# A change to a kernel

A Trainium2 kernel in raw Bass. Each change is traced through the code before it is run; then its result is given, and at the end why.

## The inputs

From the reference program:

~~~python
kernel_name = 'mk_gnn_preln_d1_gnn_r8_f63f50'
~~~

The reference program's inputs, by name, type and shape:

~~~text
x: float32 [12500, 64]
src: int32 [400000]
dst: int32 [400000]
edge_attr_3: float32 [400000, 3]
L0_gnn_W_node: float32 [3, 64, 64]
L0_gnn_W_e1: float32 [3, 3, 64]
L0_gnn_b_e1: float32 [3, 64]
L0_gnn_W_e2: float32 [3, 64, 64]
L0_gnn_b_e2: float32 [3, 64]
L0_gnn_Wa1: float32 [3, 131, 64]
L0_gnn_ba1: float32 [3, 64]
L0_gnn_Wa2: float32 [3, 64, 1]
L0_gnn_ba2: float32 [3, 1]
L0_gnn_bias: float32 [3, 64]
L0_gnn_ln_g: float32 [3, 64]
L0_gnn_ln_b: float32 [3, 64]
~~~

## The kernel

This version passes the check below. Parts that the changes do not touch are left out, as marked.

~~~python
from contextlib import ExitStack
import numpy as np
import concourse.bass as bass
from concourse import mybir
F32 = mybir.dt.float32
BF16 = mybir.dt.bfloat16
I32 = mybir.dt.int32
I16 = mybir.dt.int16
ALU = mybir.AluOpType
ACT = mybir.ActivationFunctionType
AX = mybir.AxisListType
P = 128
TILES = 5
EDGES = P * TILES
WIN = 32
WIN_BITS = 5
PARTS = 3
PICK = PARTS * WIN
TERMS = 6
SLOTS = 4
AHEAD = SLOTS - 1
PAIR = 2
GB = 7
LB = 2
STRIDE = 12
SLACK = 8
LATE = 16384
EPS = 1e-5
START = SLOTS
NUMBERS = 6
PREP = 12
BEYOND_STEPS = 9
def gnn_kernel(nc, x, src_t, dst_t, dst, eattr_t, w_node, w_node_t, w_e1, b_e1, w_e2, b_e2,
               wa1, ba1, wa2, ba2, bias, ln_g, ln_b, ident, ones, window_row, part_mask, ones_bf, first_node, out):
    N, C = x.shape
    L = w_node.shape[0]
    E = dst.shape[0]
    S = E // EDGES
    ROUNDS = S // SLOTS
    T = E // P
    BLOCKS = -(-N // P)
    GROUPS = BLOCKS // GB
    LGROUPS = BLOCKS // LB
    ROWS = LB * P
    LATEST = latest(S, N)
    LOOPED = len(looped(S, N))
    NPAD = BLOCKS * P
    FULL = N // P
    REST = N - FULL * P
    assert S * EDGES == E and S == ROUNDS * SLOTS + 1 and S % 5 == 0 and GROUPS * GB == BLOCKS
    assert GROUPS % 2 == 0 and BLOCKS % LB == 0 and ROUNDS * SLOTS % STRIDE == 0 and N + LATE < 1 << 15
    assert REST > 0 and WIN == 1 << WIN_BITS
    SP_ROWS = S // 5
    COPIES = S + AHEAD
    AFTER = list(range(LOOPED, LGROUPS))
    TURNS = [LGROUPS - len(AFTER) // 2, len(AFTER) // 2]
# ... lines 57 to 70 stand in the diff
        ps = lambda name, shape: ctx.enter_context(nc.psum_tensor(name, shape, F32))
        sem = lambda name: ctx.enter_context(nc.semaphore(name))
        dram = lambda name, shape, dt=F32: nc.dram_tensor(name, shape, dt, kind="Internal").ap()
        table = dram("gather_table", [2 * NPAD, 2 * C])
        ptable = dram("p_table", [L * NPAD, PARTS, C], BF16)
        attr_d = dram("attr_parts", [PARTS, A * E], BF16)
        rel_d = dram("dst_minus_base", [S, EDGES], I16)
        number_d = dram("supertile_numbers", [NUMBERS, S])
        acc = sb("acc", [P, ACC])
        h = sb("h", [P, BLOCKS, C])
        src_all = sb("src_all", [P, T + AHEAD * TILES], I32)
        rel_all = sb("rel_all", [P, T])
        base_i = sb("base_i", [1, S], I32)
        start_i = sb("start_i", [1, S], I32)
        start_off = sb("start_off", [P, S])
        more_i = sb("more_i", [1, S], I32)
        first_i = sb("first_i", [1, S], I32)
        total_i = sb("total_i", [1, 1], I32)
        idn = sb("idn", [P, P])
        iota_w = sb("iota_w", [P, WIN])
        pidx = sb("pidx", [P, 1])
        eps_c = sb("eps_c", [P, 1])
        wn = sb("wn", [C + 1, L, 3 * C])
        wnt = sb("wnt", [C, L, C])
        wab = sb("wab", [C, L, 2 * C])
        mask = sb("mask", [P, PARTS])
        wraw = sb("wraw", [P, L, 2 * C])
        wlow = sb("wlow", [P, L, 2 * C])
        wpart = sb("wpart", [P, PARTS, L, 2 * C], BF16)
        wsel = sb("wsel", [P, 2, L, 2 * C])
        wrow = sb("wrow", [P, L, 2 * C], BF16)
        wo = sb("wo", [P, L, C])
        every = sb("every", [P, L, 4 * C + 3])
        ba2_all = sb("ba2_all", [P, L])
# ... lines 105 to 107 left out
        msg = [msg_all[:, k * MSG:(k + 1) * MSG].rearrange("p (j f) -> p j f", j=TILES)
# ... lines 109 to 126 left out
        hT = sb("hT", [C + 1, 2, GB * P])
        tabs = sb("tabs", [P, 2, GB, 3 * C])
        plow = sb("plow", [P, GB, C])
        pparts = sb("pparts", [P, 2, GB, PARTS, C], BF16)
        accs = sb("accs", [P, 2, ROWS])
        o1 = sb("o1", [P, GB, C])
        o2 = sb("o2", [P, GB, C])
        st = sb("st", [P, 4, GB])
# ... lines 135 to 137 left out
        zeros = sb("zeros", [P, ROWS])
        xg = sb("xg", [P, 2, LB, C])
        zr_ps = ps("zr_ps", [P, 4, 512])
        out_ps = ps("out_ps", [P, 2, 512])
# ... lines 142 to 148 stand in the diff
        s_base_r = sem("base_read")
        s_prep = sem("dst_tables_ready")
        s_ln0 = sem("first_ln_step")
        s_ln0v = sem("first_variance_ready")
        s_ln0r = sem("first_root_ready")
        s_w = sem("weights_landed")
        s_comp = sem("composite_product_ready")
        s_wn = sem("composite_weights_ready")
        s_zero = sem("acc_zeroed")
# ... lines 158 to 166 left out
        s_we = sem("edge_weights_step")
# ... lines 168 to 171 left out
        s_gat = [sem(f"gathered{k}") for k in range(SLOTS)]
        s_ld = [sem(f"edge_pair_loads_landed{p}") for p in range(SLOTS // PAIR)]
# ... lines 174 to 198 left out
        s_lht = sem("new_hT_ready")
        s_ltp = sem("new_table_product_ready")
        s_lt = sem("new_tables_step")
        s_lw = [sem(f"new_tables_written{u}") for u in range(2)]
# ... lines 203 to 218 stand in the diff
            return l * S + s + (START + 1)
        def freed(l, s, ring):
            return l * S + s + (START + 1 - ring)
        def uses(l, i, k):
            return l * (ROUNDS + (k == 0)) + i
        def pair_landed(l, i, k):
            p = k // PAIR
            whole = ROUNDS * PAIR_LOADS + (LOADS if p == 0 else 0)
            alone = isinstance(i, int) and i == ROUNDS
            return l * whole + i * PAIR_LOADS + (LOADS if alone else PAIR_LOADS)
        def mark(eng):
            eng.sem_inc(s_mark, 1)
        def supertiles(eng, stages, nodes=()):
# ... lines 232 to 245 left out
            per = STRIDE // SLOTS
            plain = min(LATEST * per, ROUNDS) if nodes else ROUNDS
            with eng.Fori(1, plain) as i:
                rounds(i, None)
            if nodes and LOOPED:
                with eng.Fori(LATEST, LATEST + LOOPED) as g:
                    for r in range(per):
                        rounds(g * per + r, (g, r))
            for n in range(ROUNDS * SLOTS, last + 1):
                for lag, body in stages:
                    if n - lag < S:
                        body((n - lag) // SLOTS, n - lag, (n - lag) % SLOTS)
            turns = sorted((STRIDE * (e // 2 * 2) + at + e % 2, e, order) for e in range(len(AFTER))
# ... lines 259 to 275 stand in the diff
                        body(n - lag, (n - lag) // 2, (n - lag) % 2)
        def first_transpose_bank(u):
            return (upd_ps, out_ps)[u]
        def group_done(l, q):
# ... lines 280 to 282 left out
        def composite(l):
            return upd_ps[0:C, l // 2, (l % 2) * 2 * C:(l % 2 + 1) * 2 * C]
# ... lines 285 to 292 left out
        def beyond(eng, l, body):
            mark(eng)
            total = eng.value_load(total_i[0:1, 0:1], min_val=0, max_val=S * BLOCKS * (P // WIN))
            with eng.If(total > 0):
                with eng.Fori(0, S) as s:
                    more = eng.value_load(more_i[0:1, bass.ds(s, 1)], min_val=0, max_val=BLOCKS * (P // WIN))
# ... lines 299 to 313 left out
        def dst_flat(): return acc[0:SP_ROWS, 0:5 * EDGES].bitcast(I32)
        def st_rel(): return acc[0:SP_ROWS, 3200:3200 + 5 * EDGES // 2].bitcast(I16)
        def number(r): return acc[0:SP_ROWS, 4800:4800 + NUMBERS * 5].rearrange("p (r n) -> p r n", n=5)[:, r, :]
        def numbers(): return acc[0:SP_ROWS, 4800:4800 + NUMBERS * 5].rearrange("p (r n) -> p r n", n=5)
        def st_base(): return acc[0:SP_ROWS, 4840:4845]
        def st_top(): return acc[0:SP_ROWS, 4845:4850]
        def st_first(): return acc[0:SP_ROWS, 4850:4855]
        def st_next(): return acc[0:SP_ROWS, 4855:4860]
        def off_all(): return acc[:, 5000:5000 + S]
        def number_row(r): return acc[0:1, 5640 + (r - 2) * S:5640 + (r - 1) * S]
        def dst_cols(): return acc[:, 8200:8200 + T].bitcast(I32)
        wa2_c, bias_c, g_c, b_c = (cur[:, n * C:(n + 1) * C] for n in range(4))
        ba2_c, floor_c, row_c = (cur[:, 4 * C + n:4 * C + n + 1] for n in range(3))
        @block.sync
# ... lines 328 to 366 stand in the diff
                sp.wait_ge(s_tw[u], GROUPS * 16 + 32)
            sp.wait_ge(s_prep, PREP)
            with sp.Fori(0, L) as l:
                for u in range(2):
                    sp.wait_ge(s_lp[u], l * TURNS[u] * 16 + 16)
                sp.wait_ge(s_acc, done(l, -1))
                mark(sp)
                attr_rows = attr_d.rearrange("t (a e) -> (t a) e", a=A)
                rel_row = rel_d.rearrange("(o s) n -> o (s n)", o=1)
                def loads(s, k, p_rows, landed):
                    width = len(p_rows) * EDGES
                    ring = slice(k * EDGES, k * EDGES + width)
                    sp.dma_start(rel_ring[:, ring], rel_row[:, bass.ds(s * EDGES, width)].to_broadcast([PICK, width])).then_inc(landed, 16)
                    for n, p_row in enumerate(p_rows):
                        sp.dma_start(right[0:PICK, k + n, 0:C], ptable[bass.ds(p_row, WIN)].rearrange("n t c -> (n t) c")).then_inc(landed, 16)
                    at = PICK
                    for parts in range(PARTS, 0, -1):
                        sp.dma_start(left_ring[at:at + parts * A, ring],
                                     attr_rows[0:parts * A, bass.ds(s * EDGES, width)]).then_inc(landed, 16)
                        at += parts * A
                def window(s, v, c):
                    node = sp.value_load(start_i[0:1, bass.ds(s, 1)], min_val=0, max_val=N + WIN)
                    sp.wait_ge(s_bs, c * BEYOND_STEPS + 1)
# ... lines 390 to 392 left out
                sp.wait_ge(s_bi, l + 1)
                mark(sp)
                round_rows = []
                def step(i, s, k):
# ... lines 397 to 405 left out
                    sp.wait_ge(s_zr, freed(l, s + width - 1, SLOTS))
                    loads(s, k, round_rows[k:k + width], s_ld[k // PAIR])
                supertiles(sp, [(0, step)])
            for u in range(2):
                sp.wait_ge(s_out[u], 16 + 16 * TURNS[u] + (16 if (len(AFTER) - 1) % 2 == u else 0))
        @block.gpsimd
        def _(pool):
            pool.memset(wraw[:, :, :], 0.0)
            pool.memset(wn[:, :, :], 0.0)
            pool.memset(h[:, FULL, :], 0.0).then_inc(s_const, 1)
# ... lines 416 to 423 left out
            pool.iota(iota_w[:, :], pattern=[[1, WIN]], base=0, channel_multiplier=0,
                      allow_small_or_imprecise_dtypes=True).then_inc(s_const, 1)
# ... lines 426 to 429 left out
            def split(out_parts, whole, low, chain, n):
                pool.tensor_copy(out_parts(0), whole).then_inc(chain, 1)
                pool.wait_ge(chain, n + 1)
                pool.tensor_tensor(low, whole, out_parts(0), ALU.subtract).then_inc(chain, 1)
                pool.wait_ge(chain, n + 2)
                mark(pool)
                pool.tensor_copy(out_parts(1), low).then_inc(chain, 1)
                pool.wait_ge(chain, n + 3)
                pool.tensor_tensor(out_parts(2), low, out_parts(1), ALU.subtract).then_inc(chain, 1)
# ... lines 439 to 444 left out
            with pool.Fori(0, SPLITS // 2) as c2:
                for u in range(2):
                    split_chunk(c2 * 2 + u, c2, u)
# ... lines 448 to 455 stand in the diff
                pool.wait_ge(s_tw[u], GROUPS * 16 + 32)
            with pool.Fori(0, L) as l:
                for u in range(2):
                    pool.wait_ge(s_lw[u], l * TURNS[u] * 16 + 16)
                mark(pool)
                def gather(k, landed):
                    for j in range(TILES):
                        pool.indirect_dma_start(
                            out=msg[k][:, j, 0:2 * C], out_offset=None, in_=table,
                            in_offset=bass.IndirectOffsetOnAxis(ap=idx[:, k, j:j + 1], axis=0)).then_inc(landed, 16)
                def window(s, v, c):
                    pool.wait_ge(s_bs, c * BEYOND_STEPS + 2)
                    mark(pool)
                    gather(0, s_bg)
                    pool.wait_ge(s_bg, 16 * TILES)
                    mark(pool)
                    pool.inc_swdge_sem([s_bg], [16 * TILES], mode="sub")
# ... lines 473 to 475 left out
                def step(i, s, k):
                    pool.wait_ge(s_idx, l * COPIES + s + 1)
                    pool.wait_ge(s_sc, freed(l, s, SLOTS))
                    mark(pool)
                    gather(k, s_gat[k])
# ... lines 481 to 491 stand in the diff
                act.dma_start(wraw[rows, :, C:2 * C], w_e1.rearrange("l a c -> a l c")).then_inc(s_in, 16)
            for t in range(PARTS):
# ... lines 494 to 502 stand in the diff
                    (every[:, :, 2 * C:3 * C], ln_g.unsqueeze(0).to_broadcast([P, L, C])),
# ... lines 504 to 517 stand in the diff
            for s_ in (s_as, s_root, s_lhs, s_lht):
                act.sem_inc(s_, 1)
            def first_hT(q, i, u):
                act.wait_ge(s_tr, q + 1)
                act.copy(hT[0:C, u, 0:512], first_transpose_bank(u)[0:C, 0, :])
                act.copy(hT[0:C, u, 512:GB * P], first_transpose_bank(u)[0:C, 1, 0:GB * P - 512]).then_inc(s_ht, 1)
            def first_root(q, i, u):
                act.wait_ge(s_ln0v, q + 1)
                act.activation(st[:, 2, :], st[:, 1, :], ACT.Sqrt, bias=eps_c[:, :], scale=1.0 / C).then_inc(s_ln0r, 1)
            def first_stage(q, i, u):
                act.wait_ge(s_ln0, (q + 1) * LSTEPS + 1)
                act.copy(hs[:, u, :, :], h[:, bass.ds(q * GB, GB), :]).then_inc(s_hs, 1)
            def first_rows(q, i, u):
                act.wait_ge(s_tab, q + 1)
                act.wait_ge(s_tw[u], i * 32 + 32)
                act.copy(tabs[:, u, :, :], tab_view()[:, 0:GB, 0:3 * C]).then_inc(s_tabs, 1)
            def first_store(q, i, u):
                rows = lambda t: t[bass.ds(q * (GB * P), GB * P)].rearrange("(b p) f -> p b f", p=P)
                act.wait_ge(s_pp, q * 4 + 5)
# ... lines 537 to 546 stand in the diff
                act.wait_ge(s_cur, l + 1)
                def index_rows(k, s):
                    return act.activation(idx[:, k, :], src_all[:, bass.ds(s * TILES, TILES)], ACT.Identity,
                                          bias=row_c)
                def window(s, v, c):
# ... lines 552 to 554 left out
                    act.activation(msg[0][:, :, 2 * C:3 * C], r_part(0), ACT.Relu).then_inc(s_bs, 1)
# ... lines 556 to 559 left out
                def lay_out(i, s, k):
                    act.wait_ge(s_zsum, freed(l, s, SLOTS))
# ... lines 562 to 564 left out
                def take_r(i, s, k):
                    act.wait_ge(s_zr, done(l, s))
                    act.wait_ge(s_sc, freed(l, s, SLOTS))
                    act.activation(msg[k][:, :, 2 * C:3 * C], r_part(k % 2), ACT.Relu).then_inc(s_r, 1)
# ... lines 569 to 575 left out
                def stage_acc(q, u, v, s):
                    act.wait_ge(s_acc, done(l, s))
                    act.wait_ge(s_up, group_freed(l, q, u))
                    act.copy(accs[:, u, :], acc_group(q)).then_inc(s_as, 1)
                def load_x(q, u, v, s):
                    with act.If(l > L - 2):
                        act.wait_ge(s_o, q + (1 - u))
                        if isinstance(q, int) and q == LGROUPS - 1:
                            act.dma_start(xg[:, u, 0, :], x[FULL * P - P:FULL * P, :]).then_inc(s_xg[u], 16)
                            act.dma_start(xg[0:REST, u, 1, :], x[FULL * P:N, :]).then_inc(s_xg[u], 16)
                        else:
                            act.dma_start(xg[:, u, :, :], x[bass.ds(q * ROWS, ROWS)].rearrange("(b p) c -> p b c", p=P)).then_inc(s_xg[u], 16)
# ... lines 588 to 591 left out
                def stage_h(q, u, v, s):
                    with act.If(l < L - 1):
                        act.wait_ge(s_ub, (l * LGROUPS + q + 1) * BSTEPS + 1)
                        act.wait_ge(s_ltr, group_freed(l, q, u))
                        act.copy(hs[:, u, 0:LB, :], h_group(q)).then_inc(s_lhs, 1)
                    act.nop()
                def take_hT(q, u, v, s):
                    with act.If(l < L - 1):
                        act.wait_ge(s_ltr, group_done(l, q))
                        act.wait_ge(s_ltp, group_freed(l, q, u))
                        act.copy(hT[0:C, u, 0:ROWS], transpose_bank(u)).then_inc(s_lht, 1)
                    act.nop()
                def store(q, u, v, s):
                    with act.If(l < L - 1):
                        rows = lambda t, row: t[bass.ds(row, ROWS)].rearrange("(b p) f -> p b f", p=P)
                        act.wait_ge(s_lt, (l * LGROUPS + q) * TSTEPS + 2)
                        act.dma_start(rows(table, ((l + 1) & 1) * NPAD + q * ROWS), tabs[:, u, 0:LB, 0:2 * C]).then_inc(s_lw[u], 16)
# ... lines 609 to 613 left out
                    with act.If(l > L - 2):
                        act.wait_ge(s_o, q + 2)
                        if isinstance(q, int) and q == LGROUPS - 1:
                            act.dma_start(out[FULL * P - P:FULL * P, :], tabs[:, u, 0, 0:C]).then_inc(s_out[u], 16)
                            act.dma_start(out[FULL * P:N, :], tabs[0:REST, u, 1, 0:C]).then_inc(s_out[u], 16)
                        else:
                            act.dma_start(out[bass.ds(q * ROWS, ROWS)].rearrange("(b p) c -> p b c", p=P),
                                          tabs[:, u, 0:LB, 0:C]).then_inc(s_out[u], 16)
                    act.nop()
                supertiles(act, [(0, take_r), (1, attention), (0, indices)],
                           [(2, stage_acc), (3, load_x), (5, root), (7, stage_h), (9, take_hT), (11, store)])
        @block.tensor
# ... lines 626 to 635 stand in the diff
            t.then_inc(s_comp, 1)
            pe.wait_ge(s_wn, 1)
            mark(pe)
            def first_transposes(q, i, u):
                pe.wait_ge(s_hs, q + 1)
                mark(pe)
                for j in range(GB):
                    t = pe.transpose(first_transpose_bank(u)[0:C, j // 4, (j % 4) * P:(j % 4 + 1) * P], hs[:, u, j, :], idn[:, :])
                t.then_inc(s_tr, 1)
            def first_product(q, i, u):
                pe.wait_ge(s_ht, q + 1)
                pe.wait_ge(s_tabs, q + 1)
                for j in range(GB):
# ... lines 649 to 652 left out
            pe.wait_ge(s_tabs, GROUPS + 1)
            pe.wait_ge(s_prep, PREP)
            with pe.Fori(0, L) as l:
# ... lines 656 to 691 left out
                def table_product(q, u, v, s):
                    with pe.If(l < L - 1):
                        pe.wait_ge(s_lhs, group_done(l, q))
                        mark(pe)
                        for j in range(LB):
                            t = pe.transpose(transpose_bank(u)[:, j * P:(j + 1) * P], hs[:, u, j, :], idn[:, :])
                        t.then_inc(s_ltr, 1)
                        pe.wait_ge(s_lht, group_done(l, q))
                        for j in range(LB):
                            at = LB * C + j * 3 * C
                            t = pe.matmul(update_bank(u)[:, at:at + 3 * C], hT[:, u, j * P:(j + 1) * P],
                                          wn[:, bass.ds(l, 1), :], start=True, stop=True)
                        t.then_inc(s_ltp, 1)
                    pe.nop()
# ... lines 706 to 746 stand in the diff
                dve.scalar_tensor_tensor(mid, stats[:, 0, :].unsqueeze(2).to_broadcast([P, width, C]), -1.0 / C,
                                         raw, ALU.mult, ALU.add).then_inc(chain, 1)
                dve.wait_ge(chain, n + 2)
                dve.tensor_tensor(sq, mid, mid, ALU.mult).then_inc(chain, 1)
                dve.wait_ge(chain, n + 3)
                return dve.tensor_reduce(stats[:, 1, :], sq, axis=AX.X, op=ALU.add)
            for s_ in (s_ln0, s_pp, s_bs, s_ua, s_ub, s_lt, s_clear, s_o):
                dve.sem_inc(s_, 1)
            for s_ in (s_pick, s_zsum, s_zw, s_log, s_hot, s_ahot, s_acc):
                dve.sem_inc(s_, START)
            for u in range(2):
# ... lines 758 to 772 stand in the diff
                n = q * LSTEPS + 1
                dve.wait_ge(s_ln0r, q + 1)
                dve.reciprocal(st[:, 3, :], st[:, 2, :]).then_inc(s_ln0, 1)
                dve.wait_ge(s_ln0, n + 4)
                dve.scalar_tensor_tensor(h[:, bass.ds(q * GB, GB), :], o2[:, :, :], 0.0,
                                         st[:, 3, :].unsqueeze(2).to_broadcast([P, GB, C]),
                                         ALU.max, ALU.mult).then_inc(s_ln0, 1)
            def p_parts(part, whole, low, chain, n):
# ... lines 781 to 783 left out
                dve.tensor_tensor(low, whole, part(0), ALU.subtract).then_inc(chain, 1)
                dve.wait_ge(chain, n + 2)
                dve.tensor_copy(part(1), low).then_inc(chain, 1)
                dve.wait_ge(chain, n + 3)
                dve.tensor_tensor(part(2), low, part(1), ALU.subtract).then_inc(chain, 1)
# ... lines 789 to 819 stand in the diff
                dve.wait_ge(s_clear, l * LGROUPS + 1)
                dve.wait_ge(s_acc, done(l, -1))
                dve.tensor_copy(cur[:, :], every[:, bass.ds(l, 1), :]).then_inc(s_cur, 1)
                dve.tensor_copy(right[BOTTOM, :, :], wrow[BOTTOM, bass.ds(l, 1), :].to_broadcast([P - PICK, SLOTS, 2 * C])).then_inc(s_wer, 1)
                dve.wait_ge(s_cur, l + 1)
                def window(s, v, c):
                    node = dve.value_load(start_i[0:1, bass.ds(s, 1)], min_val=0, max_val=N + WIN)
                    at = c * BEYOND_STEPS + 1
                    dve.wait_ge(s_bs, at + 1)
                    dve.wait_ge(s_bd, (c + 1) * LOADS)
                    dve.tensor_copy(woff[:, :], start_off[:, bass.ds(s, 1)])
                    dve.drain()
                    with dve.If(v > 0):
                        with dve.Fori(0, v) as _:
                            dve.tensor_scalar(woff[:, :], woff[:, :], float(WIN), None, ALU.add)
                            dve.drain()
# ... lines 836 to 839 left out
                    dve.drain()
                    dve.tensor_tensor(hot[:, 0, :, :], iota_w[:, :].unsqueeze(1).to_broadcast([P, TILES, WIN]),
                                      drel[:, :].unsqueeze(2).to_broadcast([P, TILES, WIN]), ALU.is_equal).then_inc(s_bs, 1)
                    dve.wait_ge(s_bs, at + 4)
                    dve.wait_ge(s_br, c + 1)
                    dve.tensor_tensor(z[:, :, :], z_part(0), msg[0][:, :, 0:C], ALU.add)
                    dve.drain()
                    dve.scalar_tensor_tensor(zw[:, :, :], z[:, :, :], 0.0,
                                             wa2_c.unsqueeze(1).to_broadcast([P, TILES, C]), ALU.max, ALU.mult)
                    dve.drain()
                    dve.tensor_reduce(logit[:, 0, :], zw[:, :, :], axis=AX.X, op=ALU.add).then_inc(s_bs, 1)
                    dve.wait_ge(s_bs, at + 6)
                    dve.tensor_tensor(ahot[:, 0, :, :], hot[:, 0, :, :],
                                      a[:, 0, :].unsqueeze(2).to_broadcast([P, TILES, WIN]), ALU.mult).then_inc(s_bs, 1)
                    dve.wait_ge(s_bs, at + 8)
                    row = nc.s_assert_within(node + v * WIN, 0, N - 1)
                    win = acc[:, bass.ds(row, WIN)]
                    dve.tensor_tensor(win, win, out_ps[:, 0, 0:WIN], ALU.add).then_inc(s_bs, 1)
                beyond(dve, l, window)
                dve.drain().then_inc(s_bi, 1)
                def window_pick(i, s, k):
                    dve.wait_ge(s_ld[k // PAIR], pair_landed(l, i, k))
                    dve.wait_ge(s_zr, freed(l, s, SLOTS))
                    dve.tensor_scalar(left[k][0:PICK, :], rel[k][:, :], pidx[0:PICK, :], None, ALU.is_equal).then_inc(s_pick, 1)
                def z_sum(i, s, k):
                    dve.wait_ge(s_r, done(l, s))
                    dve.wait_ge(s_gat[k], (uses(l, i, k) + 1) * (16 * TILES))
                    dve.wait_ge(s_zw, freed(l, s, 1))
                    dve.tensor_tensor(z[:, :, :], z_part(k % 2), msg[k][:, :, 0:C], ALU.add).then_inc(s_zsum, 1)
# ... lines 869 to 873 left out
                def z_weighted(i, s, k):
                    dve.wait_ge(s_zsum, done(l, s))
                    dve.wait_ge(s_log, freed(l, s, 1))
                    dve.scalar_tensor_tensor(zw[:, :, :], z[:, :, :], 0.0,
                                             wa2_c.unsqueeze(1).to_broadcast([P, TILES, C]),
                                             ALU.max, ALU.mult).then_inc(s_zw, 1)
                def logits(i, s, k):
                    dve.wait_ge(s_zw, done(l, s))
                    dve.wait_ge(s_a, freed(l, s, 2))
                    dve.tensor_reduce(logit[:, k % 2, :], zw[:, :, :], axis=AX.X, op=ALU.add).then_inc(s_log, 1)
                def hot_times_a(i, s, k):
# ... lines 885 to 887 left out
                    dve.tensor_tensor(ahot[:, k % 2, :, :], hot[:, k % 2, :, :],
                                      a[:, k % 2, :].unsqueeze(2).to_broadcast([P, TILES, WIN]), ALU.mult).then_inc(s_ahot, 1)
                def add(i, s, k):
# ... lines 891 to 894 left out
                    dve.tensor_tensor(win, win, out_ps[:, k % 2, 0:WIN], ALU.add).then_inc(s_acc, 1)
                gain = lambda t: t.unsqueeze(1).to_broadcast([P, LB, C])
                def centre(q, u, v, s):
                    dve.wait_ge(s_as, group_done(l, q))
                    dve.tensor_copy(acc_group(q), zeros[:, :]).then_inc(s_clear, 1)
# ... lines 900 to 903 left out
                    dve.tensor_tensor(p1[:, u, :, :], update_bank(u)[:, 0:LB * C].rearrange("p (b c) -> p b c", c=C),
                                      gain(bias_c), ALU.add).then_inc(s_ua, 1)
                    dve.wait_ge(s_ua, n + 1)
                    squares(p1[:, u, :, :], p1[:, u, :, :], p2[:, u, :, :], pst[:, u, :, :], LB, s_ua, n + 1).then_inc(s_var, 1)
                def new_h(q, u, v, s):
# ... lines 909 to 912 left out
                    dve.tensor_tensor(p1[:, u, :, :], p2[:, u, :, :], pst[:, u, 3, :].unsqueeze(2).to_broadcast([P, LB, C]),
                                      ALU.mult).then_inc(s_ub, 1)
                    dve.wait_ge(s_ub, n + 2)
                    dve.tensor_tensor(p2[:, u, :, :], p1[:, u, :, :], gain(g_c), ALU.mult).then_inc(s_ub, 1)
                    dve.wait_ge(s_ub, n + 3)
                    dve.tensor_tensor(p1[:, u, :, :], p2[:, u, :, :], gain(b_c), ALU.add).then_inc(s_ub, 1)
                    dve.wait_ge(s_ub, n + 4)
                    dve.scalar_tensor_tensor(h_group(q), p1[:, u, :, :], floor_c, h_group(q), ALU.max, ALU.add).then_inc(s_ub, 1)
                def results(q, u, v, s):
# ... lines 922 to 932 left out
                    with dve.If(l > L - 2):
# ... lines 934 to 936 left out
                        dve.wait_ge(s_xg[u], v * 16 + (32 if isinstance(q, int) and q == LGROUPS - 1 else 16))
                        dve.tensor_tensor(tabs[:, u, 0:LB, 0:C], h_group(q), xg[:, u, :, :], ALU.add).then_inc(s_o, 1)
# ... lines 939 to 992 left out
~~~

## The check

Each version is built for the chip and then run in the instruction-level simulator with its race detector on. The run must end, and the outputs must be finite and agree with the reference within bounds. A version can fail by a data race, a semaphore race, a deadlock, NaN or inf, wrong values, a read of memory that it has not written, or a refusal by the build. The simulator fills memory that was never written with NaN and refuses most reads of bytes that still belong to an earlier tile.

## Change 1, to the kernel above

~~~diff
--- before.py
+++ after.py
@@ -57,14 +57,12 @@
     A = eattr_t.shape[0]
     MSG = TILES * 3 * C
     ACC = max(NPAD, 8200 + T)
-    HALF = ACC // 2
     ATTR = TERMS * A
     K = PICK + ATTR + PARTS
     BOTTOM = slice(PICK, P)
     SPLIT = 625 if (A * E // P) % 625 == 0 else A * E // P // 15
     SPLITS = A * E // P // SPLIT
-    BLANK = BLOCKS // (SPLITS - 1)
-    assert SPLITS * SPLIT * P == A * E and SPLITS % 2 == 1 and BLANK * (SPLITS - 1) == BLOCKS and 6 * SPLIT <= SLOTS * MSG and K <= P and PICK % 32 == 0
+    assert SPLITS * SPLIT * P == A * E and SPLITS % 2 == 1 and 6 * SPLIT <= SLOTS * MSG and K <= P and PICK % 32 == 0
     ctx = ExitStack()
     with ctx:
         sb = lambda name, shape, dt=F32: ctx.enter_context(nc.sbuf_tensor(name, shape, dt))
@@ -142,7 +140,8 @@
         upd_ps = ps("upd_ps", [P, 2, 512])
         s_in = sem("inputs_landed")
         s_dst = sem("flat_dst_landed")
-        s_x = sem("x_landed")
+        s_x = [sem(f"x_blocks_landed{n}") for n in range(3)]
+        s_idn = sem("first_weights_landed")
         s_const = sem("constants_made")
         s_fl = sem("flat_dst_step")
         s_base_w = sem("base_written")
@@ -203,16 +202,16 @@
         s_xg = [sem(f"x_group_landed{u}") for u in range(2)]
         s_o = sem("output_group_ready")
         s_out = [sem(f"output_written{u}") for u in range(2)]
-        s_blank = sem("odd_layers_table_blank")
         s_src = sem("src_landed")
         s_lp = [sem(f"new_p_table_written{u}") for u in range(2)]
         s_cur = sem(
 "layer_constants_ready")
         block = ctx.enter_context(nc.Block())
-        W_DMAS = 16 * (9 + 3 * L)
+        FIRST_DMAS = 16 * (6 + 3 * L)
+        W_DMAS = 16 * 6
         LOADS = 16 * (2 + PARTS)
         PAIR_LOADS = 16 * (1 + PAIR + PARTS)
-        IN_DMAS = 4 + SLOTS + 2 + 2 * TERMS + PARTS
+        IN_DMAS = 1 + SLOTS + 2 + 2 * TERMS + PARTS
         ASTEPS, BSTEPS, TSTEPS = 4, 5, 5
         LSTEPS = 5
         def done(l, s):
@@ -259,17 +258,24 @@
                            for order, (at, _) in enumerate(nodes))
             for _, e, order in turns:
                 nodes[order][1](AFTER[e], e % 2, e // 2 + (LOOPED if e % 2 == 0 else 0), S - 1)
-        def first_groups(eng, *stages):
+        def first_groups(eng, *stages, between=None):
+            between = between or {}
             last = GROUPS - 1 + max(lag for lag, _ in stages)
             peel = -(-max(lag for lag, _ in stages) // 2) * 2
             for n in range(peel):
+                if n in between:
+                    between[n]()
                 for lag, body in stages:
                     if n >= lag:
                         body(n - lag, (n - lag) // 2, (n - lag) % 2)
-            with eng.Fori(peel // 2, GROUPS // 2) as q2:
-                for u in range(2):
-                    for lag, body in stages:
-                        body(q2 * 2 + (u - lag), q2 + (u - lag) // 2, (u - lag) % 2)
+            cuts = [peel, *(n for n in sorted(between) if n > peel), GROUPS]
+            for begin, end in zip(cuts, cuts[1:]):
+                if begin in between:
+                    between[begin]()
+                with eng.Fori(begin // 2, end // 2) as q2:
+                    for u in range(2):
+                        for lag, body in stages:
+                            body(q2 * 2 + (u - lag), q2 + (u - lag) // 2, (u - lag) % 2)
             for n in range(GROUPS, last + 1):
                 for lag, body in stages:
                     if n - lag < GROUPS:
@@ -328,39 +334,40 @@
         def _(sp):
             flat_in = eattr_t.rearrange("a e -> (a e)").rearrange("(p n) -> p n", p=P)
             flat_out = attr_d.rearrange("t (p n) -> p t n", p=P)
+            for n, (b0, b1) in enumerate([(0, 2 * GB), (2 * GB, 4 * GB), (4 * GB, FULL)]):
+                sp.dma_start(h[:, b0:b1, :], x[b0 * P:b1 * P, :].rearrange("(b p) c -> p b c", p=P)).then_inc(s_x[n], 16)
             sp.dma_start(dst_flat(), dst.rearrange("(p n) -> p n", p=SP_ROWS)).then_inc(s_dst, 16)
             sp.dma_start(st_first(), first_node.rearrange("(p n) -> p n", p=SP_ROWS)).then_inc(s_dst, 16)
             for u in range(2):
                 sp.dma_start(ain[:, u, :], flat_in[:, u * SPLIT:(u + 1) * SPLIT]).then_inc(s_ai[u], 16)
             sp.wait_ge(s_const, 1)
-            sp.dma_start(h[:, 0:FULL, :], x[0:FULL * P, :].rearrange("(b p) c -> p b c", p=P)).then_inc(s_x, 16)
-            sp.dma_start(h[0:REST, FULL, :], x[FULL * P:N, :]).then_inc(s_x, 16)
+            sp.dma_start(h[0:REST, FULL, :], x[FULL * P:N, :]).then_inc(s_x[2], 16)
             sp.dma_start(dst_cols(), dst_t).then_inc(s_in, 16)
             for k in range(SLOTS):
                 sp.dma_start(left[k][PICK + ATTR:K, :], ones_bf[0:PARTS, :]).then_inc(s_in, 16)
             sp.dma_start(pidx[:, :], window_row).then_inc(s_in, 16)
-            def split_io(c, u, more, piece):
+            def split_io(c, u, more):
                 sp.wait_ge(s_as_, 4 * c + 5)
                 mark(sp)
                 sp.dma_start(flat_out[:, :, bass.ds(c * SPLIT, SPLIT)], apart[:, u, :, :]).then_inc(s_ao[u], 16)
                 if more:
                     sp.dma_start(ain[:, u, :], flat_in[:, bass.ds(c * SPLIT + 2 * SPLIT, SPLIT)]).then_inc(s_ai[u], 16)
-                if piece:
-                    sp.dma_start(table[bass.ds(NPAD + c * BLANK * P, BLANK * P)].rearrange("(b p) f -> p b f", p=P),
-                                 zeros[:, 0:2 * C].unsqueeze(1).to_broadcast([P, BLANK, 2 * C])).then_inc(s_blank, 16)
-            split_io(0, 0, True, True)
+            split_io(0, 0, True)
             sp.dma_start(src_all[:, 0:T], src_t).then_inc(s_src, 16)
+            split_io(1, 1, True)
+            with sp.Fori(1, 5) as c2:
+                for u in range(2):
+                    split_io(c2 * 2 + u, u, True)
             sp.wait_ge(s_base_w, 32)
             sp.dma_start(off_all(), number_d[0].partition_broadcast(P)).then_inc(s_base_r, 16)
             sp.dma_start(start_off[:, :], number_d[1].partition_broadcast(P)).then_inc(s_base_r, 16)
             sp.dma_start(acc[0:1, 5640:5640 + (NUMBERS - 2) * S], number_d[2:NUMBERS].rearrange("r n -> (r n)").unsqueeze(0)).then_inc(s_base_r, 16)
-            split_io(1, 1, True, True)
-            with sp.Fori(1, SPLITS // 2 - 1) as c2:
+            with sp.Fori(5, SPLITS // 2 - 1) as c2:
                 for u in range(2):
-                    split_io(c2 * 2 + u, u, True, True)
-            split_io(SPLITS - 3, 0, True, True)
-            split_io(SPLITS - 2, 1, False, True)
-            split_io(SPLITS - 1, 0, False, False)
+                    split_io(c2 * 2 + u, u, True)
+            split_io(SPLITS - 3, 0, True)
+            split_io(SPLITS - 2, 1, False)
+            split_io(SPLITS - 1, 0, False)
             for u in range(2):
                 sp.wait_ge(s_ao[u], 16 * ((SPLITS + 1 - u) // 2) + 16)
             for u in range(2):
@@ -448,8 +455,7 @@
             split_chunk(SPLITS - 1, SPLITS // 2, 0)
             pool.wait_ge(s_prep, PREP)
             mark(pool)
-            pool.memset(acc[:, 0:HALF], 0.0).then_inc(s_zero, 1)
-            pool.wait_ge(s_blank, 16 * (SPLITS - 1))
+            pool.memset(acc[:, :], 0.0).then_inc(s_zero, 1)
             for u in range(2):
                 pool.wait_ge(s_ao[u], 16 * ((SPLITS + 1 - u) // 2) + 16)
             for u in range(2):
@@ -481,11 +487,21 @@
                 supertiles(pool, [(0, step)])
         @block.scalar
         def _(act):
+            for dst_ap, src_ap in [
+                    (wnt[:, :, :], w_node_t.rearrange("l a b -> a l b")),
+                    (wab[:, :, C:2 * C], wa1[:, 0:C].rearrange("l a b -> a l b")),
+                    (wab[:, :, 0:C], wa1[:, C:2 * C].rearrange("l a b -> a l b")),
+                    (idn[:, :], ident),
+                    (hT[C:C + 1, 0, :], ones[0:1, 0:GB * P]),
+                    (hT[C:C + 1, 1, :], ones[0:1, 0:GB * P])]:
+                act.dma_start(dst_ap, src_ap).then_inc(s_idn, 16)
+            act.wait_ge(s_const, 1)
+            for l in range(L):
+                at = (l - 1) % L
+                act.dma_start(wn[0:C, at, C:2 * C], w_node[l]).then_inc(s_idn, 16)
+                act.dma_start(wn[C:C + 1, at, 0:C], ba1[l:l + 1]).then_inc(s_idn, 16)
+                act.dma_start(wn[C:C + 1, at, C:2 * C], b_e2[l:l + 1]).then_inc(s_idn, 16)
             act.dma_start(mask[:, :], part_mask).then_inc(s_in, 16)
-            act.dma_start(idn[:, :], ident).then_inc(s_in, 16)
-            act.dma_start(hT[C:C + 1, 0, :], ones[0:1, 0:GB * P]).then_inc(s_in, 16)
-            act.dma_start(hT[C:C + 1, 1, :], ones[0:1, 0:GB * P]).then_inc(s_in, 16)
-            act.wait_ge(s_const, 1)
             for t in range(TERMS):
                 rows = slice(PICK + t * A, PICK + (t + 1) * A)
                 act.dma_start(wraw[rows, :, 0:C], wa1[:, 2 * C:2 * C + A, :].rearrange("l a c -> a l c")).then_inc(s_in, 16)
@@ -494,9 +510,6 @@
                 row_ = PICK + ATTR + t
                 act.dma_start(wraw[row_:row_ + 1, :, C:2 * C], b_e1.rearrange("(o l) c -> o l c", o=1)).then_inc(s_in, 16)
             for dst_ap, src_ap in [
-                    (wnt[:, :, :], w_node_t.rearrange("l a b -> a l b")),
-                    (wab[:, :, C:2 * C], wa1[:, 0:C].rearrange("l a b -> a l b")),
-                    (wab[:, :, 0:C], wa1[:, C:2 * C].rearrange("l a b -> a l b")),
                     (wo[C:2 * C, :, :], w_e2.rearrange("l a b -> a l b")),
                     (every[:, :, 0:C], wa2.rearrange("l c a -> a l c").to_broadcast([P, L, C])),
                     (every[:, :, C:2 * C], bias.unsqueeze(0).to_broadcast([P, L, C])),
@@ -504,14 +517,6 @@
                     (every[:, :, 3 * C:4 * C], ln_b.unsqueeze(0).to_broadcast([P, L, C])),
                     (ba2_all[:, :], ba2.rearrange("l a -> a l").to_broadcast([P, L]))]:
                 act.dma_start(dst_ap, src_ap).then_inc(s_w, 16)
-            for l in range(L):
-                at = (l - 1) % L
-                act.dma_start(wn[0:C, at, C:2 * C], w_node[l]).then_inc(s_w, 16)
-                act.dma_start(wn[C:C + 1, at, 0:C], ba1[l:l + 1]).then_inc(s_w, 16)
-                act.dma_start(wn[C:C + 1, at, C:2 * C], b_e2[l:l + 1]).then_inc(s_w, 16)
-            act.wait_ge(s_fl, 10)
-            act.dma_start(number_d.rearrange("r (p n) -> p r n", p=SP_ROWS), numbers()).then_inc(s_base_w, 16)
-            act.dma_start(rel_d.rearrange("(p a) n -> p (a n)", p=SP_ROWS), st_rel()).then_inc(s_base_w, 16)
             act.sem_inc(s_tabs, 1)
             act.sem_inc(s_r, START)
             act.sem_inc(s_a, START)
@@ -537,10 +542,13 @@
                 act.dma_start(rows(table), tabs[:, u, :, 0:2 * C]).then_inc(s_tw[u], 16)
                 act.dma_start(rows(ptable.rearrange("n t c -> n (t c)")),
                               pparts[:, u, :, :, :].rearrange("p b t c -> p b (t c)")).then_inc(s_tw[u], 16)
-            first_groups(act, (1, first_hT), (0, first_root), (0, first_stage), (3, first_store), (2, first_rows))
+            def store_numbers():
+                act.wait_ge(s_fl, 10)
+                act.dma_start(number_d.rearrange("r (p n) -> p r n", p=SP_ROWS), numbers()).then_inc(s_base_w, 16)
+                act.dma_start(rel_d.rearrange("(p a) n -> p (a n)", p=SP_ROWS), st_rel()).then_inc(s_base_w, 16)
+            first_groups(act, (1, first_hT), (0, first_root), (0, first_stage), (3, first_store), (2, first_rows),
+                         between={6: store_numbers})
             act.wait_ge(s_prep, PREP)
-            act.wait_ge(s_const, 2)
-            act.copy(acc[:, HALF:], zeros[:, 0:1].to_broadcast([P, ACC - HALF])).then_inc(s_zero, 1)
             act.wait_ge(s_src, 16)
             with act.Fori(0, L) as l:
                 act.wait_ge(s_acc, done(l, -1))
@@ -626,10 +634,9 @@
         def _(pe):
             pe.sem_inc(s_zr, START)
             pe.sem_inc(s_sc, START)
-            pe.wait_ge(s_in, IN_DMAS * 16)
+            pe.wait_ge(s_idn, FIRST_DMAS)
             for s_ in (s_up, s_ltr, s_ltp):
                 pe.sem_inc(s_, 1)
-            pe.wait_ge(s_w, W_DMAS)
             for l in range(L):
                 t = pe.matmul(composite(l),
                               wnt[:, l, :], wab[:, l, :], start=True, stop=True)
@@ -706,41 +713,6 @@
                 supertiles(pe, [(0, products), (2, sums)], [(3, update_product), (9, table_product)])
         @block.vector
         def _(dve):
-            f3 = dst_flat().rearrange("p (a n) -> p a n", n=EDGES)
-            dve.wait_ge(s_dst, 32)
-            dve.tensor_reduce(st_base(), f3, axis=AX.X, op=ALU.min).then_inc(s_fl, 1)
-            dve.tensor_reduce(st_top(), f3, axis=AX.X, op=ALU.max).then_inc(s_fl, 1)
-            dve.wait_ge(s_fl, 2)
-            dve.tensor_tensor(number(4), st_top(), st_base(), ALU.subtract).then_inc(s_fl, 1)
-            dve.tensor_tensor(number(5), st_base(), st_first(), ALU.is_lt).then_inc(s_fl, 1)
-            dve.tensor_tensor(number(2), st_base(), st_first(), ALU.max).then_inc(s_fl, 1)
-            dve.tensor_scalar(st_next(), st_base(), float(WIN), None, ALU.add).then_inc(s_fl, 1)
-            dve.wait_ge(s_fl, 6)
-            dve.scalar_tensor_tensor(number(0), number(5), -float(LATE), st_base(), ALU.mult, ALU.add).then_inc(s_fl, 1)
-            dve.scalar_tensor_tensor(number(3), number(5), -float(WIN), st_next(), ALU.mult, ALU.add).then_inc(s_fl, 1)
-            dve.tensor_scalar(number(1), number(5), float(LATE - WIN), float(WIN), ALU.mult, ALU.add).then_inc(s_fl, 1)
-            dve.wait_ge(s_fl, 9)
-            dve.tensor_tensor(st_rel().rearrange("p (a n) -> p a n", n=EDGES), f3,
-                              number(0).unsqueeze(2).to_broadcast([SP_ROWS, 5, EDGES]), ALU.subtract).then_inc(s_fl, 1)
-            dve.wait_ge(s_in, IN_DMAS * 16)
-            low = lambda t: t[BOTTOM]
-            dve.tensor_copy(low(wpart)[:, 0], low(wraw)).then_inc(s_we, 1)
-            dve.wait_ge(s_we, 1)
-            dve.tensor_tensor(low(wlow), low(wraw), low(wpart)[:, 0], ALU.subtract).then_inc(s_we, 1)
-            dve.wait_ge(s_we, 2)
-            dve.tensor_copy(low(wpart)[:, 1], low(wlow)).then_inc(s_we, 1)
-            dve.wait_ge(s_we, 3)
-            dve.tensor_tensor(low(wpart)[:, 2], low(wlow), low(wpart)[:, 1], ALU.subtract).then_inc(s_we, 1)
-            dve.tensor_scalar(low(wsel)[:, 0], low(wpart)[:, 0], mask[BOTTOM, 0:1], None, ALU.mult).then_inc(s_we, 1)
-            dve.wait_ge(s_we, 5)
-            dve.scalar_tensor_tensor(low(wsel)[:, 1], low(wpart)[:, 1], mask[BOTTOM, 1:2], low(wsel)[:, 0],
-                                     ALU.mult, ALU.add).then_inc(s_we, 1)
-            dve.wait_ge(s_we, 6)
-            dve.scalar_tensor_tensor(low(wrow), low(wpart)[:, 2], mask[BOTTOM, 2:3], low(wsel)[:, 1],
-                                     ALU.mult, ALU.add).then_inc(s_we, 1)
-            dve.wait_ge(s_we, 7)
-            dve.tensor_copy(wo[0:C, :, :], idn[0:C, 0:C].unsqueeze(1).to_broadcast([C, L, C])).then_inc(s_prep, 1)
-            dve.wait_ge(s_const, 2)
             def squares(raw, sq, mid, stats, width, chain, n):
                 dve.tensor_reduce(stats[:, 0, :], raw, axis=AX.X, op=ALU.add).then_inc(chain, 1)
                 dve.wait_ge(chain, n + 1)
@@ -758,15 +730,12 @@
                 dve.sem_inc(s_lw[u], 16)
                 dve.sem_inc(s_lp[u], 16)
                 dve.sem_inc(s_out[u], 16)
-            dve.wait_ge(s_comp, 1)
-            dve.tensor_copy(every[:, :, 4 * C:4 * C + 1], ba2_all[:, :].unsqueeze(2))
-            for l in range(L):
-                at = (l - 1) % L
-                dve.tensor_copy(wn[0:C, at, 0:C], composite(l)[:, 0:C])
-                dve.tensor_copy(wn[0:C, at, 2 * C:3 * C], composite(l)[:, C:2 * C])
-            dve.drain().then_inc(s_wn, 1)
             def first_centre(q, i, u):
                 n = q * LSTEPS + 1
+                if isinstance(q, int) and q in (0, 2):
+                    dve.wait_ge(s_x[q // 2], 16)
+                if not isinstance(q, int):
+                    dve.wait_ge(s_x[2], 32)
                 dve.wait_ge(s_ln0, n)
                 squares(h[:, bass.ds(q * GB, GB), :], o1[:, :, :], o2[:, :, :], st, GB, s_ln0, n).then_inc(s_ln0v, 1)
             def first_h(q, i, u):
@@ -789,31 +758,77 @@
             def first_parts(q, i, u):
                 dve.wait_ge(s_tabs, q + 2)
                 p_parts(lambda t: pparts[:, u, :, t, :], tabs[:, u, :, 2 * C:3 * C], plow[:, :, :], s_pp, q * 4 + 1)
-            dve.wait_ge(s_x, 32)
-            first_groups(dve, (0, first_centre), (3, first_parts), (0, first_h))
-            dve.wait_ge(s_base_r, 48)
-            dve.tensor_tensor(rel_all[:, :].rearrange("p (s j) -> p s j", j=TILES),
-                              dst_cols().rearrange("p (s j) -> p s j", j=TILES),
-                              off_all().unsqueeze(2).to_broadcast([P, S, TILES]), ALU.subtract).then_inc(s_prep, 1)
-            dve.tensor_copy(base_i[0:1, :], number_row(2)).then_inc(s_prep, 1)
-            dve.tensor_copy(start_i[0:1, :], number_row(3)).then_inc(s_prep, 1)
-            dve.tensor_copy(more_i[0:1, :], number_row(4)).then_inc(s_prep, 1)
-            dve.wait_ge(s_prep, 5)
-            dve.tensor_scalar(first_i[0:1, :], more_i[0:1, :], WIN_BITS, None, ALU.arith_shift_right).then_inc(s_prep, 1)
-            dve.wait_ge(s_prep, 6)
-            dve.tensor_copy(number_row(4), first_i[0:1, :]).then_inc(s_prep, 1)
-            dve.wait_ge(s_prep, 7)
-            dve.tensor_tensor(number_row(2), number_row(4), number_row(5), ALU.add).then_inc(s_prep, 1)
-            dve.wait_ge(s_prep, 8)
-            dve.tensor_copy(more_i[0:1, :], number_row(2)).then_inc(s_prep, 1)
-            dve.tensor_tensor_scan(number_row(3), number_row(2), number_row(2), 0.0, ALU.add, ALU.bypass).then_inc(s_prep, 1)
-            dve.wait_ge(s_prep, 10)
-            dve.tensor_copy(total_i[0:1, :], number_row(3)[:, S - 1:S]).then_inc(s_prep, 1)
-            dve.tensor_tensor(first_i[0:1, :], number_row(3), number_row(2), ALU.subtract).then_inc(s_prep, 1)
+            def first_weights():
+                dve.wait_ge(s_comp, 1)
+                for l in range(L):
+                    at = (l - 1) % L
+                    dve.tensor_copy(wn[0:C, at, 0:C], composite(l)[:, 0:C])
+                    dve.tensor_copy(wn[0:C, at, 2 * C:3 * C], composite(l)[:, C:2 * C])
+                dve.drain().then_inc(s_wn, 1)
+            def supertile_bases():
+                f3 = dst_flat().rearrange("p (a n) -> p a n", n=EDGES)
+                dve.wait_ge(s_dst, 32)
+                dve.tensor_reduce(st_base(), f3, axis=AX.X, op=ALU.min).then_inc(s_fl, 1)
+                dve.tensor_reduce(st_top(), f3, axis=AX.X, op=ALU.max).then_inc(s_fl, 1)
+                dve.wait_ge(s_fl, 2)
+                dve.tensor_tensor(number(4), st_top(), st_base(), ALU.subtract).then_inc(s_fl, 1)
+                dve.tensor_tensor(number(5), st_base(), st_first(), ALU.is_lt).then_inc(s_fl, 1)
+                dve.tensor_tensor(number(2), st_base(), st_first(), ALU.max).then_inc(s_fl, 1)
+                dve.tensor_scalar(st_next(), st_base(), float(WIN), None, ALU.add).then_inc(s_fl, 1)
+                dve.wait_ge(s_fl, 6)
+                dve.scalar_tensor_tensor(number(0), number(5), -float(LATE), st_base(), ALU.mult, ALU.add).then_inc(s_fl, 1)
+                dve.scalar_tensor_tensor(number(3), number(5), -float(WIN), st_next(), ALU.mult, ALU.add).then_inc(s_fl, 1)
+                dve.tensor_scalar(number(1), number(5), float(LATE - WIN), float(WIN), ALU.mult, ALU.add).then_inc(s_fl, 1)
+                dve.wait_ge(s_fl, 9)
+                dve.tensor_tensor(st_rel().rearrange("p (a n) -> p a n", n=EDGES), f3,
+                                  number(0).unsqueeze(2).to_broadcast([SP_ROWS, 5, EDGES]), ALU.subtract).then_inc(s_fl, 1)
+            def edge_weights():
+                dve.wait_ge(s_w, W_DMAS)
+                dve.tensor_copy(every[:, :, 4 * C:4 * C + 1], ba2_all[:, :].unsqueeze(2))
+                dve.wait_ge(s_in, IN_DMAS * 16)
+                low = lambda t: t[BOTTOM]
+                dve.tensor_copy(low(wpart)[:, 0], low(wraw)).then_inc(s_we, 1)
+                dve.wait_ge(s_we, 1)
+                dve.tensor_tensor(low(wlow), low(wraw), low(wpart)[:, 0], ALU.subtract).then_inc(s_we, 1)
+                dve.wait_ge(s_we, 2)
+                dve.tensor_copy(low(wpart)[:, 1], low(wlow)).then_inc(s_we, 1)
+                dve.wait_ge(s_we, 3)
+                dve.tensor_tensor(low(wpart)[:, 2], low(wlow), low(wpart)[:, 1], ALU.subtract).then_inc(s_we, 1)
+                dve.tensor_scalar(low(wsel)[:, 0], low(wpart)[:, 0], mask[BOTTOM, 0:1], None, ALU.mult).then_inc(s_we, 1)
+                dve.wait_ge(s_we, 5)
+                dve.scalar_tensor_tensor(low(wsel)[:, 1], low(wpart)[:, 1], mask[BOTTOM, 1:2], low(wsel)[:, 0],
+                                         ALU.mult, ALU.add).then_inc(s_we, 1)
+                dve.wait_ge(s_we, 6)
+                dve.scalar_tensor_tensor(low(wrow), low(wpart)[:, 2], mask[BOTTOM, 2:3], low(wsel)[:, 1],
+                                         ALU.mult, ALU.add).then_inc(s_we, 1)
+                dve.wait_ge(s_we, 7)
+                dve.tensor_copy(wo[0:C, :, :], idn[0:C, 0:C].unsqueeze(1).to_broadcast([C, L, C])).then_inc(s_prep, 1)
+            def supertile_tables():
+                dve.wait_ge(s_base_r, 48)
+                dve.tensor_tensor(rel_all[:, :].rearrange("p (s j) -> p s j", j=TILES),
+                                  dst_cols().rearrange("p (s j) -> p s j", j=TILES),
+                                  off_all().unsqueeze(2).to_broadcast([P, S, TILES]), ALU.subtract).then_inc(s_prep, 1)
+                dve.tensor_copy(base_i[0:1, :], number_row(2)).then_inc(s_prep, 1)
+                dve.tensor_copy(start_i[0:1, :], number_row(3)).then_inc(s_prep, 1)
+                dve.tensor_copy(more_i[0:1, :], number_row(4)).then_inc(s_prep, 1)
+                dve.wait_ge(s_prep, 5)
+                dve.tensor_scalar(first_i[0:1, :], more_i[0:1, :], WIN_BITS, None, ALU.arith_shift_right).then_inc(s_prep, 1)
+                dve.wait_ge(s_prep, 6)
+                dve.tensor_copy(number_row(4), first_i[0:1, :]).then_inc(s_prep, 1)
+                dve.wait_ge(s_prep, 7)
+                dve.tensor_tensor(number_row(2), number_row(4), number_row(5), ALU.add).then_inc(s_prep, 1)
+                dve.wait_ge(s_prep, 8)
+                dve.tensor_copy(more_i[0:1, :], number_row(2)).then_inc(s_prep, 1)
+                dve.tensor_tensor_scan(number_row(3), number_row(2), number_row(2), 0.0, ALU.add, ALU.bypass).then_inc(s_prep, 1)
+                dve.wait_ge(s_prep, 10)
+                dve.tensor_copy(total_i[0:1, :], number_row(3)[:, S - 1:S]).then_inc(s_prep, 1)
+                dve.tensor_tensor(first_i[0:1, :], number_row(3), number_row(2), ALU.subtract).then_inc(s_prep, 1)
+            first_groups(dve, (0, first_centre), (3, first_parts), (0, first_h),
+                         between={2: first_weights, 4: supertile_bases, 6: edge_weights, 10: supertile_tables})
             dve.wait_ge(s_ln0, GROUPS * LSTEPS + 1)
             for u in range(2):
                 dve.wait_ge(s_tw[u], GROUPS * 16 + 32)
-            dve.wait_ge(s_zero, 2)
+            dve.wait_ge(s_zero, 1)
             dve.wait_ge(s_prep, PREP)
             with dve.Fori(0, L) as l:
                 dve.wait_ge(s_ub, l * LGROUPS * BSTEPS + 1)
~~~

### Trace

1. The diff, in order.
- Setup: HALF and BLANK go.
- Semaphores: s_x becomes three; s_idn is new; s_blank goes; FIRST_DMAS is new; W_DMAS and IN_DMAS shrink.
- `first_groups`: gains `between`, which runs a body before step n in the peel or cuts the Fori there.
- Sync: h loads in three pieces plus the rest; no blanking of table; the `s_base_w` section moves after split chunk 9.
- GpSimd: one memset of all of acc.
- Scalar: first weights go first, on s_idn; the number stores move into `between={6: ...}`; the acc copy goes.
- Tensor: waits s_idn instead of s_in and s_w.
- Vector: preliminary blocks become functions run at n = 2, 4, 6, 10; the s_const 2 wait goes; s_zero is awaited at 1.

2. DMA counts. s_idn takes 6 listed DMAs and 3 per layer, which equals `16 * (6 + 3 * L)`. s_w takes wo, wa2, bias, ln_g, ln_b, ba2: 6. s_in takes mask 1, dst_cols 1, left 4, pidx 1, 2*TERMS = 12, PARTS = 3: 22, and `1 + SLOTS + 2 + 2 * TERMS + PARTS` = 1+4+2+12+3 = 22. All three waits ask for the full total, which the Trainium skill (DMA page) gives as the point where all data has landed. Closed.

3. Pieces of h. Do the groups read only landed blocks? Group q covers blocks 7q to 7q+6. On Vector max lag is 3, so peel = 4 and q = 0..3 are ints. q = 0 waits `s_x[0]` at 16 for blocks 0..13, covering q = 0, 1; q = 2 waits `s_x[1]` for 14..27, covering q = 2, 3. From the Fori on, q is not an int and `dve.wait_ge(s_x[2], 32)` covers the rest, both DMAs of that semaphore together. The REST load follows s_const 1, which the memset of `h[:, FULL, :]` increments. Closed by the 32.

4. Split chunks on Sync. BLANK's old assertion and K <= P leave A = 3 where SPLIT is 625, so SPLITS = 15. The new order is 0, 1, then c2 = 1..4 (c = 2..9), the base section, c2 = 5 (c = 10, 11), then 12, 13, 14. Each chunk occurs once, and loads reach 14 at c = 12. Is there a cycle with the base section? It waits s_base_w, made by Scalar before its n = 6 after s_fl 10, made by Vector before its n = 4. Vector waits s_base_r only before n = 10. Sync's chunks depend on GpSimd splits, none of whose printed lines wait for Vector. No cycle is shown here.

5. PREP. edge_weights adds 1; supertile_tables adds rel_all 1, three copies (5 so far), then 6, 7, 8, two more (10), then two (12). PREP = 12. s_zero at 1 matches the single memset, which comes after `pool.wait_ge(s_prep, PREP)`. Closed.

6. first_weights on Vector, at n = 2. The removed block ran before any group. Now `for n in range(peel)` runs the stages of n = 0 and n = 1 first, then `between[2]()`. Its `dve.drain().then_inc(s_wn, 1)` is the only printed source of s_wn. Is anything needed by n = 0 or 1 behind s_wn?
Tensor: after the composite products come `pe.wait_ge(s_wn, 1)`, then the definition of `first_transposes`, whose last transpose does `t.then_inc(s_tr, 1)`. So no transpose is issued until s_wn is 1.

7. Scalar's first trips. Its stages are `(1, first_hT), (0, first_root), (0, first_stage), (3, first_store), (2, first_rows)`, taken in that order at each n.
- n = 0: first_root(0) waits s_ln0v 1 and raises s_ln0r to 1; first_stage(0) waits s_ln0 at LSTEPS + 1 = 6 and raises s_hs to 1.
- n = 1: first_hT(0) comes first, since n >= 1. It does `act.wait_ge(s_tr, q + 1)`, that is s_tr >= 1. Only after it does first_root(1) follow, which would raise s_ln0r to 2.

8. Vector's first trips, with stages `(0, first_centre), (3, first_parts), (0, first_h)`.
- n = 0: first_centre(0) raises s_ln0v to 1; first_h(0) waits s_ln0r 1, which Scalar gives at n = 0.
- n = 1: first_centre(1) raises s_ln0v to 2; first_h(1) does `dve.wait_ge(s_ln0r, q + 1)`, that is s_ln0r >= 2.
- n = 2: first_weights would come here.

9. Putting these together: Vector's first_h(1) needs s_ln0r 2 from Scalar's first_root(1); that stands behind first_hT(0), which needs s_tr 1 from Tensor; that stands behind `pe.wait_ge(s_wn, 1)`; that needs first_weights, which stands behind first_h(1). Could a start value break it? The printed opening increments cover s_tabs, s_r, s_a, s_as, s_root, s_lhs, s_lht on Scalar, s_zr, s_sc, s_up, s_ltr, s_ltp on Tensor, and s_ln0, s_pp, s_bs and others on Vector. Neither s_tr, s_ln0r nor s_wn is among them, and s_tr and s_ln0r are awaited at plain q + 1. Each engine has its own instruction stream, and each of these waits stands in it ahead of the work it would release. The cycle is closed on every schedule. In the earlier order first_weights preceded first_h(1), so the cycle is new.

10. Remaining places. `every`'s ba2 column now follows s_w 96 in edge_weights, and s_prep comes later on Vector. Closed. The odd half of table is no longer blanked; whether a gather reads it unwritten depends on left-out lines.
Removing the s_const 2 waits leaves first_root's eps_c ordered only if its writer precedes the first s_const increment; that writer is left out. A race there is possible but not shown.

11. Weighing. The only fault certain from printed lines is the four-link wait cycle among Vector, Scalar and Tensor at the second group, long before the layers run. A race on eps_c could be met earlier, but rests on left-out lines. The forecast is a hang in the first node groups.

Verdict before the run: it deadlocks (chance of passing: 3 in 100).

### Result

The version failed with a data race.

~~~text
RaceCondition: Single-core race (core 0)
READ(eps_c) without proper synchronization with prior op WRITE(eps_c) which is Pool instruction #12, but this READ is only synchronized with Pool instructions through #7.
Prior Instruction I-512 :  PL Memset out=[dt.float32@eps_c_set:[[1, 128], [1, 1]]] mode=Const constant=925353388 
Current Instruction I-998 : ACT Activation wait:S[first_variance_ready]>=1 out=[dt.float32@st_set+14:[[28, 128], [1, 7]]] in=[dt.float32@st_set+7:[[28, 128], [1, 7]], dt.float32@eps_c_set:[[1, 128], [1, 1]], 0.015625, 0] func=ActivationFunctionType.Sqrt  update:S[first_root_ready]++1
~~~

## Trying a fix

Step 10 named this race: Scalar's I-998 reads eps_c, written by Pool memset #12, with Pool ordered only through #7. Removing Vector's s_const 2 wait did it; restoring it before the groups reaches Scalar through s_ln0v. Step 9's wait cycle is mended too, by running first_weights before n = 1.

~~~diff
--- before.py
+++ after.py
@@ -824,6 +824,7 @@
                 dve.tensor_copy(total_i[0:1, :], number_row(3)[:, S - 1:S]).then_inc(s_prep, 1)
                 dve.tensor_tensor(first_i[0:1, :], number_row(3), number_row(2), ALU.subtract).then_inc(s_prep, 1)
+            dve.wait_ge(s_const, 2)
             first_groups(dve, (0, first_centre), (3, first_parts), (0, first_h),
-                         between={2: first_weights, 4: supertile_bases, 6: edge_weights, 10: supertile_tables})
+                         between={1: first_weights, 4: supertile_bases, 6: edge_weights, 10: supertile_tables})
             dve.wait_ge(s_ln0, GROUPS * LSTEPS + 1)
             for u in range(2):
~~~

The restored wait precedes every s_ln0v increment, so first_root reads eps_c in order. At n = 0 Vector needs only first_root(0), which needs no transpose; first_weights then releases s_wn before first_h(1). Tensor keeps its wait, since the composites lie in upd_ps, the first transpose bank. Pool's constants wait for no group. Left-out lines, the moved s_prep work and the table half no longer blanked could still hide a fault. Chance of passing: 80 in 100.

The patched version failed with a data race.

~~~text
RaceCondition: Single-core race (core 0)
READ(h) without proper synchronization with prior op WRITE(h) that updates x_blocks_landed2 to 16, but this READ only waited on x_blocks_landed2 >= 0.
Prior Instruction I-54 :  SP DMACopy out=[dt.float32@h_set+1792:[[6272, 128], [64, 69], [1, 64]]] in=[dt.float32@x_dram_set+229376:[[256, 32], [8192, 69], [1, 256]]] queue=qSPDynamicHW mode=Copy oob_is_err=True cce_op=AluOpType.bypass single_packet=False dst_dge_shape=(262144, 4, 256, 69, 1048576, 32, 0, 1) ant_dge_precooked=False  update:S[x_blocks_landed2]+=16
Current Instruction I-3190 : DVE TensorReduce wait:S[first_ln_step]>=21 out=[dt.float32@st_set:[[28, 128], [1, 7]]] in=[dt.float32@h_set+1792:[[6272, 128], [64, 7], [1, 64]]] op=AluOpType.add axis=AxisListType.X  update:S[first_ln_step]++1
~~~

### A second try, on top of the first

The eps_c race is gone and Vector has passed the second group, so the first try cured both faults and a hidden one shows. I-3190 waits first_ln_step 21, which is q = 4, and reads h from 1792 = 28 * 64, block 28. I-54 is Sync's third piece; no wait on s_x[2] preceded the read. `between` cuts the loop at 4 and 6, so its first part is `Fori(2, 3)`, one trip. The skipped wait shows that its index is likely a plain int there, so q = 4 misses both branches; step 3 took it for a loop value. The change's `if not isinstance(q, int)` test is the fault. Every q outside 0 to 3 must wait for 32, int or not; testing the value in first_centre keeps loop and pieces as they are.

~~~diff
--- before.py
+++ after.py
@@ -735,5 +735,5 @@
                 if isinstance(q, int) and q in (0, 2):
                     dve.wait_ge(s_x[q // 2], 16)
-                if not isinstance(q, int):
+                if not (isinstance(q, int) and q < 4):
                     dve.wait_ge(s_x[2], 32)
                 dve.wait_ge(s_ln0, n)
~~~

Groups 0 to 3 lie in the first two pieces; any later group, under an int or a loop value, now waits for both DMAs on s_x[2]. Those depend only on s_const 1, so no cycle arises, and repeated waits at 32 change no count. Scalar and Tensor get h through Vector's semaphores. What remains is the later part: the number tables, Sync's one-trip split loop, and gathers from a table whose odd half is no longer blanked. Chance of passing: 82 in 100.

The patched version passed the check.

The run bears out the skipped wait and the one-trip index read as an int. It does not test the `s_const` wait and key 1 apart, and the patched version was not run on a chip. The patch cures the faults and keeps the change. Vector's first centre now waits for Pool's constants too; `act.wait_ge(s_const, 2)` before Scalar's groups would avoid that. "Vector needs only first_root(0)" is false: it also waits for `s_x[0]`. "Pool's constants wait for no group" guesses at left-out lines.

## Why change 1 failed

The rule is from the Trainium skill's overview: engines run in parallel and are ordered only through semaphores. Before the change, Vector's `dve.wait_ge(s_const, 2)` stood ahead of every group, and its later `s_ln0v` increment carried that order to Scalar's Sqrt. On a chip the Sqrt could likewise read an unwritten `eps_c`; elapsed time may hide it, but nothing orders it (not run).

The second fault has the same rule with a DMA as the writer: a read must be ordered after the completion of the DMA that fills its bytes, as by a wait on its completion count. Before the change one `dve.wait_ge(s_x, 32)` covered all of `h` ahead of `first_groups`, whatever kind of index a group had. With the wait inside the body and chosen by the index's type, q = 4 and 5 match neither test and have no cover; q = 1 and 3 match neither as well, but the waits of q = 0 and 2 cover their blocks.

The trace in hindsight. Steps 10 and 11 ranked the first race away: "A race there is possible but not shown", because the writer is left out. The printed order decides it. The `h` memset carrying the first `s_const` increment is Pool's third printed instruction, and every omitted Pool line comes after it. The printed Sync, Scalar and Vector openings write no `eps_c`, and Tensor cannot write SBUF. So a Pool writer follows the first increment, and q = 0's Sqrt precedes the cycle at n = 1.

The cycle in steps 6 to 9 follows from the printed code but was not run: the race stopped the simulator first. The patched version lacks it, because `between={1: first_weights` raises s_wn before `first_h(1)`.

Step 3's "From the Fori on, q is not an int" was asserted unchecked, and the runs went against it at q = 4. Its "Closed by the 32" fell with it, and step 11's "The only fault certain from printed lines" weighed only the cycle.

Step 4's A = 3 does not follow from the two assertions it cites: A = 1, with SPLITS = 5, would meet them if BLOCKS were a multiple of 4. The printed inputs rule it out: 12500 rows of x give FULL = 97, as do the second message's 69 blocks from block 28, so BLOCKS is 98, and A = 1 is out.

To carry over. When a block is moved out of a preamble and a semaphore wait moves with it or is dropped, list every constant that wait covered for other engines through later semaphores, and compare the position of the increment still awaited with where the constant's writer can stand on its queue. Where a wait depends on whether an index is an int, try every part of a cut loop, one-trip parts included.
